# A change to a kernel

A Trainium2 kernel in raw Bass. Each change is traced through the code before it is run; then its result is given, and at the end why.

## The inputs

From the reference program:

~~~python
kernel_name = 'mk_gps_d2_gnn_r8_e9a270'
~~~

The reference program's inputs, by name, type and shape:

~~~text
x: float32 [1250, 512]
src: int32 [21250]
dst: int32 [21250]
L0_gnn_Wl1: float32 [512, 512]
L0_gnn_bl1: float32 [512]
L0_gnn_Wr1: float32 [512, 512]
L0_gnn_Wl2: float32 [512, 512]
L0_gnn_bl2: float32 [512]
L0_gnn_Wr2: float32 [512, 512]
L0_mix_Wq: float32 [512, 512]
L0_mix_Wk: float32 [512, 512]
L0_mix_Wv: float32 [512, 512]
L0_mix_W1: float32 [512, 512]
L0_mix_W2: float32 [512, 512]
L0_ffn_Wg: float32 [512, 8]
L0_ffn_bg: float32 [8]
L0_ffn_W1: float32 [8, 512, 256]
L0_ffn_b1: float32 [8, 256]
L0_ffn_W2: float32 [8, 256, 512]
L0_ffn_b2: float32 [8, 512]
L1_gnn_W1: float32 [512, 1024]
L1_gnn_b1: float32 [1024]
L1_gnn_W2: float32 [1024, 512]
L1_gnn_b2: float32 [512]
L1_mix_W_qk: float32 [1024, 512]
L1_ffn_ln_g: float32 [512]
L1_ffn_ln_b: float32 [512]
L1_ffn_Wq: float32 [512, 512]
L1_ffn_Wk: float32 [512, 512]
L1_ffn_Wv: float32 [512, 512]
L1_ffn_Wo: float32 [512, 512]
L1_ffn_qn_g: float32 [64]
L1_ffn_kn_g: float32 [64]
L1_ffn_gate_W: float32 [512, 8]
L1_ffn_gate_b: float32 [8]
L1_ffn_W1: float32 [8, 512, 256]
L1_ffn_b1: float32 [8, 256]
L1_ffn_W2: float32 [8, 256, 512]
L1_ffn_b2: float32 [8, 512]
~~~

## The kernel

This version passes the check below. Parts that the changes do not touch are left out, as marked.

~~~python
from contextlib import ExitStack
import concourse.bass as bass
from concourse import mybir
F32 = mybir.dt.float32
F32R = mybir.dt.float32r
BF16 = mybir.dt.bfloat16
F16 = mybir.dt.float16
I32 = mybir.dt.int32
ALU = mybir.AluOpType
ACT = mybir.ActivationFunctionType
AX_X = mybir.AxisListType.X
N = 1250
D = 512
TILE = 125
NT = N // TILE
FB = D // 128
CH = [(0, 500), (500, 500), (1000, 250)]
E = 8
HID = 256
HEADS, DH = 8, 64
# ... lines 21 to 29 left out
def build(nc, x, src, dst, L0_gnn_Wl1, L0_gnn_bl1, L0_gnn_Wr1, L0_gnn_Wl2, L0_gnn_bl2, L0_gnn_Wr2,
# ... lines 31 to 37 left out
    with ctx:
        def at(name, shape, dt, offset):
            return nc.alloc_sbuf_tensor_at(name, shape, dt, offset=offset)
# ... lines 41 to 45 left out
        class Pair:
            def __init__(self, name, shape, offset, size=None, lo_at=None):
                size = lo_at - offset if lo_at else size or 4 * width(shape[1:])
                self.hi = at(name + "_hi", shape, F32R, offset)
                self.hi32 = AsF32(self.hi)
                self.lo = at(name + "_lo", shape, F32R, offset + size)
                self.lo32 = at(name + "_was", shape, F32, offset + size)
# ... lines 53 to 57 left out
        BASE = 16512
        A0 = BASE
        SLOT = 20480
        S = [A0 + 50016 + SLOT * k for k in range(6)]
        WA0 = S[5] + SLOT
        WB0 = WA0 + 16384
        M0 = WB0 + 16384
        CNTB = at("CNTB", [128, N], F32, M0)
        ident = at("ident", [128, 128], F32, M0 + 5024)
# ... lines 67 to 70 left out
        cols = at("cols", [128, 40], F32, m + 128)
# ... lines 72 to 77 left out
        zero = at("zero", [128, 8], F32, m + 1088)
# ... lines 79 to 129 left out
        PS = ctx.enter_context(nc.psum_tensor("PS", [128, BANKS, 512], F32))
# ... lines 131 to 163 left out
        zT = Pair("zT", [128, FB, N], S[2], SLOT)
        h1T = Pair("h1T", [128, FB, N], S[1], lo_at=S[5])
        y3 = Pair("y3", [125, NT, D], S[4], lo_at=S[0])
# ... lines 167 to 169 left out
        b2B = at("b2B", [125, D], F32, S[1] + 12288)
        gt_ = at("gt", [125, D], F32, S[1] + 14336)
        hxT = Pair("hxT", [128, FB, N], S[2], SLOT)
        QA = at("QA", [128, HEADS, N], F32R, A0)
# ... lines 174 to 199 stand in the diff
        torch_w = {"Wl1": L0_gnn_Wl1, "Wr1": L0_gnn_Wr1, "Wl2": L0_gnn_Wl2, "Wr2": L0_gnn_Wr2,
                   "Wqk0": L1_mix_W_qk[0:D, :], "Wqk1": L1_mix_W_qk[D:2 * D, :]}
        WT = {k: dram("WT_" + k, (D, D)) for k in torch_w}
        xa = dram("x_mixed", (N, D))
        xb = dram("x_r2", (N, D))
        xc = dram("x_one", (N, D))
        xd = dram("x_two", (N, D))
        xe = dram("x_mix1", (N, D))
        xf = dram("x_three", (N, D))
        def sem(name):
            return ctx.enter_context(nc.semaphore(name))
        filled = [sem(f"filled{b}") for b in range(BANKS)]
        drained = [sem(f"drained{b}") for b in range(BANKS)]
        hi_done = sem("hi_done")
# ... lines 214 to 255 left out
        y3_hi, y3_ready = sem("y3_hi"), sem("y3_ready")
        b2_in, x3_sum = sem("b2_in"), sem("x3_sum")
        hx_hi, hx_ready = sem("hx_hi"), sem("hx_ready")
        v_hi, v_ready = sem("v_hi"), sem("v_ready")
# ... lines 260 to 269 stand in the diff
            assert key not in place
            place[key] = (bank_, uses[bank_])
        ring_at = [0]
        def plan_ring(keys, ring=tuple(range(BANKS))):
            for key in keys:
                plan(key, ring[ring_at[0] % len(ring)])
                ring_at[0] += 1
# ... lines 277 to 373 left out
                plan_ring([("pv", i - 3)])
        HX = [(f, c) for f in range(FB) for c in range(3)]
        PIECES = [(a, i, q) for i in range(NT) for a in range(2) for q in range(i // 4 + 1)]
        def piece_width(i, q):
# ... lines 378 to 385 stand in the diff
                    plan_ring([("p" + w, i)])
                if i >= 1:
# ... lines 388 to 394 stand in the diff
        CHUNKS = [(b, c) for b in range(FB) for c in range(3)]
        OPENS = [g for g, st in enumerate(STEPS) if st[2] == 0 and st[3] == 0]
        LAG = 3
        def last_key(c):
            return (CH[c][0] + CH[c][1]) // TILE - 1
# ... lines 400 to 429 stand in the diff
        def bank(key):
            return PS[:, place[key][0], :]
        def completed(eng, key, later=0):
            b, n = place[key]
            eng.wait_ge(filled[b], later + n)
        def carried(eng, key, later=0):
            b, n = place[key]
            eng.wait_ge(drained[b], later + n)
        def drain(ins, key):
            ins.then_inc(drained[place[key][0]], 1)
# ... lines 440 to 463 left out
        def unit_split(eng, name):
            eng.wait_ge(unit_ready, unit_no[name][2])
# ... lines 466 to 468 left out
        act_his, dve_los = [], []
        block = ctx.enter_context(nc.Block())
        @block.sync
        def _(sp):
# ... lines 473 to 650 left out
        def _(pool):
            steps = [0]
            def link(ins):
                steps[0] += 1
                ins.then_inc(pool_step, 1)
                pool.wait_ge(pool_step, steps[0])
# ... lines 657 to 666 left out
            def rounded(pair):
                was = pair.lo32[:]
                none = zero[0:was.shape[0], 0:1].broadcast_to((was.shape[0], was.shape[1] * was.shape[2]))\
                    .rearrange("p (b n) -> p b n", b=was.shape[1])
                return pool.tensor_tensor(pair.hi[:], was, none, ALU.add)
            def split(name):
                region, landed_, _ = unit_no[name]
# ... lines 674 to 677 left out
                pool.tensor_tensor(pair.lo[:], pair.lo32[:], pair.hi32[:], ALU.subtract).then_inc(unit_ready, 1)
# ... lines 679 to 697 left out
            def split_gate_weights(s):
                pool.wait_ge(moe_in[s], 48)
                for n, pair in enumerate((WgP[s], b2P[s])):
                    rounded(pair).then_inc(wg_hi, 1)
                    pool.wait_ge(wg_hi, 2 * s + n + 1)
                    pool.tensor_tensor(pair.lo[:], pair.lo32[:], pair.hi32[:], ALU.subtract).then_inc(wg_ready, 1)
            def split_experts(s):
                def part(e, e_, m):
# ... lines 706 to 710 left out
                    pool.tensor_tensor(pair.lo[:], pair.lo32[:], pair.hi32[:], ALU.subtract).then_inc(w_ready[m], 1)
# ... lines 712 to 723 left out
            def x_plus_acc(s, i):
                carried(pool, ("eo", s, 6, i))
                x_landed(pool, (("xm0", "xm1")[s], i))
                pool.tensor_tensor(xm[i % WIDE][:], xm[i % WIDE][:], acc[:, i, :], ALU.add).then_inc(x2_sum, 1)
# ... lines 728 to 741 left out
            for i in range(NT):
# ... lines 743 to 746 left out
                pool.tensor_tensor(kacc[:], kacc[:], kx[i % 3][:], ALU.add).then_inc(kacc_done, 1)
            completed(pool, ("kv", FB - 1))
            for i in range(NT):
                pool.tensor_tensor(xn2.lo32[:, i, :], xn2.hi32[:, i, :], xn2.lo[:, i, :].bitcast(F32), ALU.add)\
# ... lines 751 to 768 stand in the diff
                if part == "hi":
                    pool.wait_ge(wo_in, 16)
                    pool.tensor_tensor(Wo.hi[:, kb, :], Wo.lo32[:, kb, :], zero[:, 0:1].broadcast_to((128, D)),
                                       ALU.add).then_inc(wo_hi, 1)
                else:
# ... lines 774 to 793 stand in the diff
                x_plus_acc(1, i)
        @block.scalar
        def _(act):
            def hi(key, dst_, src_):
                completed(act, key)
                act_his.append(key)
                act.activation(dst_, src_, ACT.Copy).then_inc(hi_done, 1)
# ... lines 801 to 809 left out
            def work_hi(key):
                if key[0] == "wt":
                    _, w, ib = key
                    hi(key, {"k": WA, "2": W2T, "q": WB}[w].hi[:, ib, :], bank(key))
                elif key[0] == "mi":
                    b = key[1]
                    act.wait_ge(mi_sum, b + 1)
                    act.activation(MI.hi[:, b, :], MI.lo32[:, b, :], ACT.Copy).then_inc(mi_hi, 1)
# ... lines 818 to 820 left out
            for i in range(NT + 1):
                if i + 1 < NT:
                    ln_sqrt(0, i + 1)
                if i < NT:
                    act.wait_ge(ln_xnf, i + 1)
                    act.activation(xn.hi[:, i, :], xnf[i % 2][:], ACT.Copy).then_inc(ln_hi, 1)
# ... lines 827 to 830 left out
            def k_exp(b):
# ... lines 832 to 834 left out
                o_ = 8 * (b % 2)
# ... lines 836 to 840 left out
            for b in range(FB + 1):
                if b + 1 < FB:
                    k_exp(b + 1)
                if b < FB:
# ... lines 845 to 852 left out
                    drain(act.activation(c1f[:], bank(("c1", b)), ACT.Copy), ("c1", b))
                    hi(("c1t", b), c1[b % 2].hi[:], bank(("c1t", b)).rearrange("p (c d) -> p c d", c=FB))
                if b > 0:
                    carried(act, ("cx", b - 1))
                    act.activation(ctxp.hi[:, b - 1, :], cxt[:], ACT.Copy).then_inc(cx_hi, 1)
# ... lines 858 to 865 left out
            for i in range(NT):
                if i + 1 < NT:
                    q_exp(i + 1)
                for key in torch_after(i):
                    _, name, ib = key
# ... lines 871 to 874 left out
                    drain(act.activation(wout[n % 2][:, ib, :], bank(key), ACT.Copy), key)
# ... lines 876 to 988 left out
            for g in range(NQ):
# ... lines 990 to 994 left out
                for i in (2 * g, 2 * g + 1):
                    act.wait_ge(xs_scaled, i + 1)
                    act.activation(xn2.hi[:, i, :], xn2.lo32[:, i, :], ACT.Copy).then_inc(xs_hi, 1)
            for n, (f, c) in enumerate(HX):
                o, w = CH[c]
                carried(act, ("z", f, c))
                act.activation(zT.hi[:, f, o:o + w], zT.lo32[:, f, o:o + w], ACT.Copy).then_inc(z_hi, 1)
            x_stored(act, ("xq", NT - 2))
            x_stored(act, ("xq", NT - 1))
            for hf in range(2):
                for f, c in HX:
# ... lines 1006 to 1012 left out
                    act.activation(h1T.hi[:, f, o:o + w], h1T.lo32[:, f, o:o + w], ACT.Copy).then_inc(h1_hi, 1)
                for i in range(NT):
                    key = ("yy", hf, i)
                    if hf == 0:
                        completed(act, key)
                        drain(act.activation(y3.lo32[:, i, :], bank(key)[0:TILE, :], ACT.Copy,
                                             scale=dinc[:, i:i + 1]), key)
                    else:
                        carried(act, key)
                        act.activation(y3.hi[:, i, :], y3.lo32[:, i, :], ACT.Copy).then_inc(y3_hi, 1)
            def gained(i):
# ... lines 1024 to 1032 left out
                act.activation(hxT.hi[:, :, sl], hxT.lo32[:, :, sl], ACT.Copy).then_inc(hx_hi, 1)
            def v_out(i):
                completed(act, ("pv", i))
                drain(act.activation(V32[:, i, :], bank(("pv", i))[0:TILE, :], ACT.Copy), ("pv", i))
# ... lines 1037 to 1053 left out
            def roots(s, i):
                c = 8 * (i % 2)
                act.wait_ge(unit_sum, NT * s + i + 1)
                act.activation(cols[0:TILE, 16 + c:24 + c], cols[0:TILE, c:c + 8], ACT.Sqrt).then_inc(unit_root, 1)
            even, odd = slice(0, HEADS, 2), slice(1, HEADS, 2)
            up, down = slice(0, DH), slice(DH, 2 * DH)
            def transposed(w, i):
                return bank(("t" + w, i))[:, 0:FB * TILE].rearrange("p (b n) -> p b n", b=FB)
            for s, (w, dst_, gain) in enumerate((("q", QA, "qn_g"), ("k", KA, "kn_g"))):
# ... lines 1063 to 1065 left out
                for i in range(NT):
# ... lines 1067 to 1073 left out
                    act.activation(dst_[up, even, sl], t_[up], ACT.Copy, scale=g_[up])
                    act_his.append(key)
                    act.activation(dst_[down, odd, sl], t_[down], ACT.Copy, scale=g_[down]).then_inc(hi_done, 1)
                    if w == "k":
                        act.wait_ge(hi_done, len(act_his))
                        act.activation(KA[down, even, sl], KA32[up, even, sl], ACT.Copy)
                        act.activation(KA[up, odd, sl], KA32[down, odd, sl], ACT.Copy).then_inc(k_twice, 1)
            def used_by_v(eng, g):
                b, c, a, j = STEPS[g]
                if j == last_key(c):
# ... lines 1084 to 1121 stand in the diff
                hi(("wo", f, c), yT.hi[:, f, o:o + w], bank(("wo", f, c))[:, 0:w])
            hiddens(1, ACT.Gelu_apprx_tanh)
# ... lines 1124 to 1129 stand in the diff
                dve.wait_ge(dve_step, steps[0])
            def lo(key, dst_, src_, hi_):
                dve_los.append(key)
                dve.wait_ge(hi_done, len(dve_los))
                drain(dve.tensor_tensor(dst_, src_, hi_, ALU.subtract), key)
            def ln_stats(s, i, x_):
# ... lines 1136 to 1141 left out
                dve.tensor_scalar(st[:, 8:9], st[:, 7:8], EPS, None, ALU.add).then_inc(ln_var, 1)
            def ln_norm(s, i, x_, xnf_):
# ... lines 1144 to 1147 left out
                dve.tensor_scalar(xnf_, x_, st[:, 6:7], st[:, 10:11], ALU.subtract, ALU.mult).then_inc(ln_xnf, 1)
# ... lines 1149 to 1152 left out
            def work_lo(key):
                if key[0] == "wt":
                    _, w, ib = key
# ... lines 1156 to 1160 left out
                elif key[0] == "mi":
# ... lines 1162 to 1166 left out
                    dve.tensor_tensor(MI.lo32[:, b, sl], MI.lo32[:, b, sl], ident[:], ALU.add).then_inc(mi_sum, 1)
# ... lines 1168 to 1190 left out
            def k_maxs(b):
                o_ = 8 * (b % 2)
# ... lines 1193 to 1195 left out
                dve.tensor_reduce(cols[:, o_ + 3:o_ + 4], cols[:, o_:o_ + 3], AX_X, ALU.max,
                                  negate=True).then_inc(k_max, 1)
            k_maxs(0)
            for b in range(FB + 1):
                if b + 1 < FB:
                    k_maxs(b + 1)
                if b < FB:
# ... lines 1203 to 1208 left out
                    o_ = 8 * (b % 2)
# ... lines 1210 to 1225 left out
            def q_maxs(i):
                completed(dve, ("q", i))
                c = 16 + 4 * (i % 2)
                dve.tensor_reduce(cols[0:TILE, c:c + 1], bank(("q", i))[0:TILE, :], AX_X, ALU.max,
                                  negate=True).then_inc(q_max, 1)
# ... lines 1231 to 1549 left out
                drain(dve.scalar_tensor_tensor(out=xq[i % 2][:], in0=bank(("mx", i))[0:TILE, :],
                                               scalar=cols[0:TILE, c + 1:c + 2], in1=xq[i % 2][:],
                                               op0=ALU.mult, op1=ALU.add), ("mx", i))
# ... lines 1553 to 1574 left out
            for n, (f, c) in enumerate(HX):
# ... lines 1576 to 1579 left out
                drain(dve.tensor_tensor(z_, bank(key)[:, 0:w], CNTB[:, o:o + w], ALU.mult), key)
                dve.wait_ge(z_hi, n + 1)
                dve.tensor_tensor(zT.lo[:, f, o:o + w], z_, zT.hi32[:, f, o:o + w], ALU.subtract).then_inc(z_ready, 1)
            for hf in range(2):
                for n, (f, c) in enumerate(HX):
                    o, w = CH[c]
                    dve.wait_ge(h1_hi, hf * len(HX) + n + 1)
                    dve.tensor_tensor(h1T.lo[:, f, o:o + w], h1T.lo32[:, f, o:o + w], h1T.hi32[:, f, o:o + w],
                                      ALU.subtract).then_inc(h1_ready, 1)
                if hf == 0:
                    continue
                for i in range(NT):
# ... lines 1592 to 1598 left out
                    dve.tensor_tensor(y3.lo[:, i, :], y_, y3.hi32[:, i, :], ALU.subtract).then_inc(y3_ready, 1)
# ... lines 1600 to 1605 left out
            for i in range(NT + 1):
                if i < NT:
# ... lines 1608 to 1612 left out
                    dve.scalar_tensor_tensor(out=xg[i % WIDE][:], in0=gt_[:], scalar=0.0, in1=xg[i % WIDE][:],
                                             op0=ALU.max, op1=ALU.add).then_inc(x3_sum, 1)
# ... lines 1615 to 1629 left out
            def unit_sums(s, i):
# ... lines 1631 to 1636 left out
                dve.tensor_scalar(cols[0:TILE, c:c + 8], cols[0:TILE, c:c + 8], 1e-12, (1.0, 1.0 / DH)[s], ALU.add,
                                  ALU.mult).then_inc(unit_sum, 1)
            def unit_norm(s, w, i):
# ... lines 1640 to 1647 left out
                drain(dve.tensor_tensor(unit[i % 2][:].rearrange("p (h d) -> p h d", h=HEADS),
                                        bank(("p" + w, i))[0:TILE, :].rearrange("p (h d) -> p h d", h=HEADS),
                                        r.rearrange("p (h a) -> p h a", a=1).broadcast_to((TILE, HEADS, DH)),
                                        ALU.mult), ("p" + w, i))
            def max_part(key):
                b = key[1]
                if key[0] == "mx":
                    _, b, a, i, q = key
                    completed(dve, key)
                    ins = dve.tensor_reduce(chmax[:, a, i, q:q + 1], bank(key)[0:TILE, 0:piece_width(i, q)], AX_X,
                                            ALU.max)
                    drain(ins, key)
                    if key == ("mx", b, *PIECES[-1]):
# ... lines 1661 to 1674 stand in the diff
            dve.memset(chmax[:], -3e38).then_inc(att_ready, 1)
            for s, (w, gain) in enumerate((("q", "qn_g"), ("k", "kn_g"))):
                g_ = ccol[:, COL[gain]:COL[gain] + 1]
                unit_sums(s, 0)
                unit_norm(s, w, 0)
                for i in range(NT):
# ... lines 1681 to 1687 left out
                    dve.wait_ge(hi_done, len(dve_los))
                    if w == "q":
                        outs = (QA[down, even, sl], QA[up, odd, sl])
                        ins = (QA32[up, even, sl], QA32[down, odd, sl])
                    else:
                        outs = (KLO[up, :, sl], KLO[down, :, sl])
                        ins = (KA32[up, even, sl], KA32[down, odd, sl])
                    for a in range(2):
                        half = (up, down)[a]
                        last = dve.scalar_tensor_tensor(out=outs[a], in0=t_[half], scalar=g_[half], in1=ins[a],
                                                        op0=ALU.mult, op1=ALU.subtract)
                    drain(last, key)
                    if w == "k" and i >= 2:
# ... lines 1701 to 1752 stand in the diff
            logits_less_max(1)
            softmax_scale(1)
            dve.tensor_tensor(gate[:], ex[1][:], over(gred[1][:, 2, :]), ALU.mult).then_inc(gate_ready, 1)
            experts_added(1)
# ... lines 1757 to 1759 left out
        def _(pe):
            def mm3(out_, l, r, start, stop):
                pe.matmul(out_, l[0], r[0], start=start, stop=False)
                pe.matmul(out_, l[0], r[1], start=False, stop=False)
                return pe.matmul(out_, l[1], r[0], start=False, stop=stop)
            def opened(key, later=0):
                b, n = place[key]
                if n > 1:
                    pe.wait_ge(drained[b], later + (n - 1))
                return PS[:, b, :]
            def done(ins, key):
                ins.then_inc(filled[place[key][0]], 1)
            def of(p, *idx):
                return (p.hi[idx], p.lo[idx])
            al = slice(None)
            def blk(b, w=128):
                return slice(b * w, (b + 1) * w)
# ... lines 1777 to 1794 left out
            def work(key):
                if key[0] == "wt":
                    _, w, ib = key
# ... lines 1798 to 1897 left out
            def tile_counts(half, os, od, first, last):
                for j in range(NT):
                    o_ = PS[0:TILE, 3 * half + j // 4, blk(j % 4)]
# ... lines 1901 to 1985 left out
            def _(fast_):
# ... lines 1987 to 2001 left out
            def _(fast_):
# ... lines 2003 to 2116 left out
            def _(fast_):
# ... lines 2118 to 2134 left out
            def _(fast_):
# ... lines 2136 to 2145 left out
            def scores_for_max(key):
                if key[0] == "mx":
                    _, b, a, i, q = key
                    h = 2 * b + a
                    o = opened(key)[0:TILE]
                    w_ = piece_width(i, q)
                    even_w = w_ + w_ % 2
                    diagonal = q == i // 4
                    ins = pe.matmul(o[:, 0:even_w], QA[:, h, blk(i, TILE)], KA[:, h, 500 * q:500 * q + even_w],
                                    start=True, stop=not diagonal)
                    if diagonal:
                        ins = pe.matmul(o[:, w_ - TILE:w_], identb[0:TILE, 0:TILE], causal[:], start=False, stop=True)
                    done(ins, key)
                else:
                    _, b, c = key
                    o_, w_ = CH[c]
# ... lines 2162 to 2168 stand in the diff
                unit_split(pe, unit_)
                for i in range(NT + 1):
                    if i < NT:
                        product(("p" + w, i), opened(("p" + w, i))[0:TILE, :],
                                [(of(hxT, al, kb, blk(i, TILE)), of(W, al, kb, al)) for kb in range(FB)])
# ... lines 2174 to 2180 left out
                    if w == "k" and i >= 3:
                        carried(pe, ("tq", NT - 1))
                        pe.wait_ge(k_twice, i - 1)
                        for key in pieces_of(i - 3):
                            scores_for_max(key)
            def scores(g):
                b, c, a, j = STEPS[g]
                h = 2 * b + a
                q0 = CH[c][0]
                off, w = valid(c, j)
                key = ("sT", g)
                o = opened(key)[0:TILE]
# ... lines 2193 to 2207 stand in the diff
                key = ("ov", b, c, a)
# ... lines 2209 to 2245 stand in the diff
            for f, c in WO:
                o, w = CH[c]
                if f == 0:
                    pe.wait_ge(ot_ready, 3 * FB - 2 + c)
                product(("wo", f, c), opened(("wo", f, c))[:, 0:w],
                        [(of(Wo, al, kb, blk(f)), (OT[:, kb, 0, o:o + w], OT[:, kb, 1, o:o + w])) for kb in range(FB)])
# ... lines 2252 to 2264 left out
def kernel(**inputs):
# ... lines 2266 to 2271 left out
    for name in _INS:
        a = _np.ascontiguousarray(inputs[name])
        arrays[f"in_{name}_dram"] = a
        args.append(nc.dram_tensor(f"in_{name}_dram", a.shape, _mybir.dt.from_np(a.dtype), kind="ExternalInput").ap())
    args.append(nc.dram_tensor("out_0_dram", (N, D), _mybir.dt.float32, kind="ExternalOutput").ap())
# ... lines 2277 to 2279 left out
~~~

## The check

Each version is built for the chip and then run in the instruction-level simulator with its race detector on. The run must end, and the outputs must be finite and agree with the reference within bounds. A version can fail by a data race, a semaphore race, a deadlock, NaN or inf, wrong values, a read of memory that it has not written, or a refusal by the build. The simulator fills memory that was never written with NaN and refuses most reads of bytes that still belong to an earlier tile. The race detector takes semaphore waits and drains, with what follows from them, as order. Queue order serves between TensorE's matmuls and transposes, except in the row-tile case below; on another engine it does not order a compute instruction's write after an earlier compute instruction's read, whatever the distance. It also counts as data races, when nothing orders them, two engines on one PSUM bank and 32-partition quadrant, reads included; two matmuls from different row tiles of one tiling mode into one bank and quadrant; and two Pool instructions in which different Q7 cores both read or both write the same 16 partitions, the cores being counted from each operand's start partition. A wait on an engine's compute instruction covers its earlier compute instructions. Most reads of SBUF or PSUM bytes last written under another tensor's name are refused, padding included.

## Change 1, to the kernel above

~~~diff
--- before.py
+++ after.py
@@ -174,26 +174,25 @@
         QA32 = AsF32(QA)
         KA = at("KA", [128, HEADS, N], F32R, S[0])
         KA32 = AsF32(KA)
-        KLO = at("KLO", [128, FB, N], F32R, S[4])
+        KLO = at("KLO", [128, FB, N], F32R, S[4] + 64)
         V32 = at("V32", [125, NT, D], F32, S[5])
-        V = Pair("V", [125, NT, D], S[2], SLOT)
+        VROW, VHI, VLO, VEND = 10496, 128, 5248, 10368
+        VV = at("VV", [125, VROW], F32R, S[2] - 960)
         sqr = [at(f"sqr{r}", [125, D], F32, A0 + 40000 + 2048 * r) for r in range(2)]
         unit = [at(f"unit{r}", [125, D], F32, A0 + 44096 + 2048 * r) for r in range(2)]
         XA, XB = A0 + 40000, WB0
-        sel = at("sel", [128, 2, 128], F32R, XA)
-        rowmax = [at(f"rowmax{r}", [128, N], F32R, (M0, WA0 + 10048)[r]) for r in range(2)]
-        sacc = [at(f"sacc{a}", [125, 500], F32, XA + 1024 + 2016 * a) for a in range(2)]
+        QX = [at(f"QX{r}", [128, 2, 500], F32R, (M0, XA)[r]) for r in range(2)]
+        SUM = at("SUM", [128, 500], F32, XA + 4000)
         NP, NPT = 3, 4
         P = [at(f"P{r}", [125, 500], F32, WA0 + 2016 * r) for r in range(NP)]
-        QZ = [at(f"QZ{r}", [128, 2, 500], F32R, (XA + 5056, WA0 + 6048)[r]) for r in range(2)]
+        KLX = [at(f"KLX{r}", [128, 2, N], F32R, (WA0 + 6048, S[5])[r]) for r in range(2)]
         Wo = Pair("Wo", [128, FB, D], S[0])
         PT = [Pair(f"PT{r}", [125, 500], XB + 4032 * r, 2016) for r in range(NPT)]
         chmax = at("chmax", [125, 2, NT, 3], F32, XA + 9088)
-        negm = at("negm", [125, NT, 2], F32, XA + 9344)
-        ones64 = at("ones64", [125, DH], F32, XA + 9440)
+        negm = at("negm", [125, NT, 64], F32, XA + 6016)
         maskall = at("maskall", [125, 125], BF16, XA + 9696)
-        OT32 = at("OT32", [128, FB, N], F32, S[5])
         OT = at("OT", [128, FB, 2, N], F32R, A0)
+        OT32 = at("OT32", [128, FB, 2, N], F32, A0)
         yT = Pair("yT", [128, FB, N], S[2], SLOT)
         def dram(name, shape):
             return nc.dram_tensor(name, shape, F32, kind="Internal").ap()
@@ -260,10 +259,11 @@
         squared, unit_sum, unit_root, unit_done = (sem(n) for n in ("squared", "unit_sum", "unit_root", "unit_done"))
         k_twice = sem("k_twice")
         att_ready, max_found = sem("att_ready"), sem("max_found")
-        qz_zero, qz_ready = sem("qz_zero"), sem("qz_ready")
-        p_hi, p_ready, p_added, pt_used = sem("p_hi"), sem("p_ready"), sem("p_added"), sem("pt_used")
+        qx_zero, qx_own, klx_ready, vv_ends = sem("qx_zero"), sem("qx_own"), sem("klx_ready"), sem("vv_ends")
+        sums_out, inverted = sem("sums_out"), sem("inverted")
+        p_hi, p_ready, pt_used = sem("p_hi"), sem("p_ready"), sem("pt_used")
         wo_in, wo_hi, wo_ready = sem("wo_in"), sem("wo_hi"), sem("wo_ready")
-        ot_whole, ot_hi, ot_ready = sem("ot_whole"), sem("ot_hi"), sem("ot_ready")
+        ot_hi, ot_ready = sem("ot_hi"), sem("ot_ready")
         place, uses = {}, [0] * BANKS
         def plan(key, bank_):
             uses[bank_] += 1
@@ -378,8 +378,6 @@
             return min(4, i + 1 - 4 * q) * TILE
         def pieces_of(i):
             return [("mx", 0, *p) for p in PIECES if p[1] == i]
-        def max_work(b):
-            return [("mx", b, *p) for p in PIECES] + [("mt", b, c) for c in range(3)]
         for w in ("q", "k"):
             for i in range(NT + 1):
                 if i < NT:
@@ -388,7 +386,7 @@
                     plan_ring([("t" + w, i - 1)])
                 if w == "k" and i >= 3:
                     plan_ring(pieces_of(i - 3))
-        plan_ring(pieces_of(NT - 2) + pieces_of(NT - 1) + [("mt", 0, c) for c in range(3)])
+        plan_ring(pieces_of(NT - 2) + pieces_of(NT - 1) + [("mt", 0, 0)])
         STEPS = [(b, c, a, j) for b in range(FB) for c in range(3) for a in range(2)
                  for j in range((CH[c][0] + CH[c][1]) // TILE)]
         PER_PAIR = len(STEPS) // FB
@@ -400,30 +398,35 @@
         def valid(c, j):
             o, w = CH[c]
             return (2 * TILE if TILE * j - o >= 2 * TILE else 0), w
-        def chunk_after(g):
-            if g >= LAG:
-                b, c, a, j = STEPS[g - LAG]
+        def ended(g, ago):
+            g -= ago + LAG
+            if 0 <= g < len(STEPS):
+                b, c, a, j = STEPS[g]
                 if a == 1 and j == last_key(c):
-                    return (b, c)
+                    return 3 * b + c
+            return None
+        def pieces_at(g):
+            b, at_ = g // PER_PAIR + 1, g % PER_PAIR
+            first = at_ + at_ // 6
+            return [("mx", b, *p) for p in PIECES[first:first + 1 + (at_ % 6 == 5)]] if 0 <= g and b < FB else []
+        def tops_at(g):
+            for n in range(1, len(OPENS)):
+                if g == (OPENS[n - 1] + 3 if n % 3 else OPENS[n] - 8):
+                    return n
             return None
         ring_at[0] = 0
         ov_no = [0]
-        between = []
         for g in range(len(STEPS) + LAG):
             if g < len(STEPS):
                 plan(("sT", g), g % 3)
-                if g % PER_PAIR == 0 and STEPS[g][0] + 1 < FB:
-                    between = max_work(STEPS[g][0] + 1)
             if g >= LAG:
                 b, c, a, j = STEPS[g - LAG]
                 if j == 0:
                     plan(("ov", b, c, a), 4 + ov_no[0] % 3)
                     ov_no[0] += 1
-                if a == 1 and j == last_key(c):
-                    plan_ring([("ss", b, c)], (3, 7))
-            if between and not chunk_after(g - 1):
-                plan_ring([between.pop(0)], (3, 7))
-        assert not between
+            plan_ring(pieces_at(g), (3, 7))
+            if tops_at(g):
+                plan_ring([("mt", *CHUNKS[tops_at(g)])], (3, 7))
         WO = [(f, c) for c in range(3) for f in range(FB)]
         plan_ring([("wo", f, c) for f, c in WO])
         plan_moe(1)
@@ -751,18 +754,51 @@
                     .then_inc(xs_whole, 1)
             for name in ("gW1a", "gW2a", "gW1b", "gW2b", "aWv", "aWq", "aWk"):
                 split(name)
+            up, down = slice(0, DH), slice(DH, 2 * DH)
+            def k_frame(r):
+                link(pool.memset(KLX[r][down, 0, :].bitcast(F32), 0.0))
+                link(pool.memset(KLX[r][up, 1, :].bitcast(F32), 0.0))
+                link(pool.memset(KLX[r][DH:DH + 1, 0, :].bitcast(F32), 1.0))
+                link(pool.memset(KLX[r][0:1, 1, :].bitcast(F32), 1.0))
+            def k_own(b):
+                link(pool.tensor_copy(KLX[b % 2][up, 0, :], KLO[up, b, :].bitcast(F32)))
+                pool.tensor_copy(KLX[b % 2][down, 1, :], KLO[down, b, :].bitcast(F32)).then_inc(klx_ready, 1)
+                pool.wait_ge(klx_ready, b + 1)
+            def q_frame(r):
+                link(pool.memset(QX[r][down, 0, :].bitcast(F32), 0.0))
+                pool.memset(QX[r][up, 1, :].bitcast(F32), 0.0).then_inc(qx_zero, 1)
+                pool.wait_ge(qx_zero, r + 1)
+            def q_own(n):
+                b, c = CHUNKS[n]
+                o, w = CH[c]
+                if n >= 2:
+                    completed(pool, ("sT", OPENS[n - 1] - 1))
+                link(pool.tensor_copy(QX[n % 2][up, 0, 0:w], QA32[up, 2 * b, o:o + w]))
+                pool.tensor_copy(QX[n % 2][down, 1, 0:w], QA32[down, 2 * b + 1, o:o + w]).then_inc(qx_own, 1)
+                pool.wait_ge(qx_own, n + 1)
+            completed(pool, ("pq", NT - 1))
+            k_frame(0)
+            q_frame(0)
             completed(pool, ("tk", NT - 1))
-            for r in range(2):
-                link(pool.memset(QZ[r][DH:128, 0, :].bitcast(F32), 0.0))
-                link(pool.memset(QZ[r][0:DH, 1, :].bitcast(F32), 0.0))
-            link(pool.memset(rowmax[0][:].bitcast(F32), 0.0))
-            pool.memset(rowmax[1][:].bitcast(F32), 0.0).then_inc(qz_zero, 1)
-            pool.wait_ge(qz_zero, 1)
+            carried(pool, ("tk", NT - 1))
+            k_own(0)
+            q_own(0)
+            q_frame(1)
+            q_own(1)
+            for at_, value in ((0, 1.0), (64, 0.0), (VEND, 1.0), (VEND + 64, 0.0)):
+                ins = pool.memset(VV[:, at_:at_ + 64].bitcast(F32), value)
+            ins.then_inc(vv_ends, 1)
+            pool.wait_ge(vv_ends, 1)
             none = zero[0:TILE, 0:1].broadcast_to((TILE, D))
             for i in range(NT):
-                pool.tensor_tensor(V.hi[:, i, :], V32[:, i, :], none, ALU.add).then_inc(v_hi, 1)
+                hi_ = VV[:, VHI + D * i:VHI + D * i + D]
+                pool.tensor_tensor(hi_, V32[:, i, :], none, ALU.add).then_inc(v_hi, 1)
                 pool.wait_ge(v_hi, i + 1)
-                pool.tensor_tensor(V.lo[:, i, :], V32[:, i, :], V.hi32[:, i, :], ALU.subtract).then_inc(v_ready, 1)
+                pool.tensor_tensor(VV[:, VLO + D * i:VLO + D * i + D], V32[:, i, :], hi_.bitcast(F32), ALU.subtract)\
+                    .then_inc(v_ready, 1)
+            pool.wait_ge(v_ready, NT)
+            k_frame(1)
+            k_own(1)
             wo_work = [(part, kb) for kb in range(FB) for part in ("hi", "lo")]
             def split_wo(n):
                 part, kb = wo_work[n]
@@ -774,20 +810,13 @@
                     pool.wait_ge(wo_hi, kb + 1)
                     pool.tensor_tensor(Wo.lo[:, kb, :], Wo.lo32[:, kb, :], Wo.hi32[:, kb, :], ALU.subtract)\
                         .then_inc(wo_ready, 1)
-            for g, (b, c, a, j) in enumerate(STEPS):
-                carried(pool, ("sT", g))
-                off, w = valid(c, j)
-                if j == 0:
-                    if (b, c) != (0, 0):
-                        completed(pool, ("ss", *((b, c - 1) if c else (b - 1, 2))))
-                    pool.tensor_tensor(sacc[a][:, 0:w], P[g % NP][:, 0:w], zero[0:TILE, 0:1].broadcast_to((TILE, w)),
-                                       ALU.add).then_inc(p_added, 1)
-                else:
-                    pool.wait_ge(p_added, g)
-                    pool.tensor_tensor(sacc[a][:, off:w], sacc[a][:, off:w], P[g % NP][:, off:w], ALU.add)\
-                        .then_inc(p_added, 1)
-                if b == FB - 1 and (g % PER_PAIR) % 4 == 3 and (g % PER_PAIR) // 4 < len(wo_work):
-                    split_wo((g % PER_PAIR) // 4)
+            for n in range(2, len(CHUNKS)):
+                q_own(n)
+                if n % 3 == 0 and n // 3 + 1 < FB:
+                    completed(pool, ("sT", OPENS[n] - 1))
+                    k_own(n // 3 + 1)
+            for n in range(len(wo_work)):
+                split_wo(n)
             split_gate_weights(1)
             split_experts(1)
             for i in range(NT):
@@ -1084,38 +1113,50 @@
                     completed(eng, ("ov", b, c, a))
                 else:
                     eng.wait_ge(pt_used, sum(st[3] < last_key(st[1]) for st in STEPS[:g + 1]))
+            def sums(n):
+                b, c = CHUNKS[n]
+                o, w = CH[c]
+                for a in range(2):
+                    completed(act, ("ov", b, c, a))
+                    if n > 0:
+                        carried(act, ("ov", *CHUNKS[n - 1], a))
+                act.activation(SUM[up, 0:w], bank(("ov", b, c, 0))[down, 0:w], ACT.Copy)
+                act.activation(SUM[down, 0:w], bank(("ov", b, c, 1))[up, 0:w], ACT.Copy).then_inc(sums_out, 1)
             def out_hi(n):
                 b, c = CHUNKS[n]
                 o, w = CH[c]
-                act.wait_ge(ot_whole, n + 1)
-                act.activation(OT[:, b, 0, o:o + w], OT32[:, b, o:o + w], ACT.Copy).then_inc(ot_hi, 1)
-            def q_alone(n):
+                for a in range(2):
+                    carried(act, ("ov", b, c, a))
+                act.activation(OT[:, b, 0, o:o + w], OT32[:, b, 1, o:o + w], ACT.Copy).then_inc(ot_hi, 1)
+            def tops(n):
                 b, c = CHUNKS[n]
-                o, w = CH[c]
+                key = ("mt", b, c)
+                w = CH[c][1]
+                completed(act, key)
                 if n >= 2:
                     completed(act, ("sT", OPENS[n - 1] - 1))
-                for a, half in enumerate((up, down)):
-                    ins = act.activation(QZ[n % 2][half, a, 0:w], QA32[half, 2 * b + a, o:o + w], ACT.Copy)
-                ins.then_inc(qz_ready, 1)
-            completed(act, ("tk", NT - 1))
-            act.wait_ge(hi_done, len(act_his))
-            q_alone(0)
+                act.wait_ge(qx_zero, n % 2 + 1)
+                act.activation(QX[n % 2][DH:DH + 1, 0, 0:w], bank(key)[0:1, 0:w], ACT.Copy)
+                drain(act.activation(QX[n % 2][0:1, 1, 0:w], bank(key)[32:33, 0:w], ACT.Copy), key)
+            tops(0)
             for g, (b, c, a, j) in enumerate(STEPS):
                 key = ("sT", g)
                 off, w = valid(c, j)
                 completed(act, key)
-                if g in OPENS and OPENS.index(g) + 1 < len(OPENS):
-                    q_alone(OPENS.index(g) + 1)
                 if g >= NP:
                     act.wait_ge(p_ready, g - NP + 1)
-                    act.wait_ge(p_added, g - NP + 1)
                 drain(act.activation(P[g % NP][:, off:w], bank(key)[0:TILE, off:w], ACT.Exp), key)
                 carried(act, key)
                 if g >= NPT:
                     used_by_v(act, g - NPT)
                 act.activation(PT[g % NPT].hi[:, off:w], P[g % NP][:, off:w], ACT.Copy).then_inc(p_hi, 1)
-                if (b, c) != (0, 0) and (a, j) == (1, 1):
-                    out_hi(3 * b + c - 1)
+                if tops_at(g - 1):
+                    tops(tops_at(g - 1))
+                if ended(g, 1) is not None:
+                    sums(ended(g, 1))
+                if ended(g, 7) is not None:
+                    out_hi(ended(g, 7))
+            sums(len(CHUNKS) - 1)
             out_hi(len(CHUNKS) - 1)
             for f, c in WO:
                 o, w = CH[c]
@@ -1124,6 +1165,8 @@
         @block.vector
         def _(dve):
             steps = [0]
+            def blk(t, w=TILE):
+                return slice(t * w, (t + 1) * w)
             def link(ins):
                 steps[0] += 1
                 ins.then_inc(dve_step, 1)
@@ -1661,14 +1704,8 @@
                         carried(dve, key)
                         if b > 0:
                             completed(dve, ("mt", b - 1, 2))
-                        dve.tensor_reduce(negm[:].rearrange("p t a -> p a t"), chmax[:], AX_X, ALU.max,
-                                          negate=True).then_inc(max_found, 1)
-                else:
-                    _, b, c = key
-                    o, w = CH[c]
-                    completed(dve, key)
-                    dve.wait_ge(max_found, b + 1)
-                    drain(dve.tensor_copy(rowmax[b % 2][0:2, o:o + w], bank(key)[0:2, 0:w]), key)
+                        dve.tensor_reduce(negm[:].rearrange("p t (a z) -> p a t z", a=2)[:, :, :, 0], chmax[:], AX_X,
+                                          ALU.max, negate=True).then_inc(max_found, 1)
             even, odd = slice(0, HEADS, 2), slice(1, HEADS, 2)
             up, down = slice(0, DH), slice(DH, 2 * DH)
             completed(dve, ("a3", NT - 1))
@@ -1701,52 +1738,51 @@
                         dve.wait_ge(att_ready, 1)
                         for key in pieces_of(i - 2):
                             max_part(key)
+            def invert(n, t):
+                b, c = CHUNKS[n]
+                dve.wait_ge(sums_out, n + 1)
+                if t < CH[c][1] // TILE:
+                    dve.reciprocal(SUM[:, blk(t)], SUM[:, blk(t)]).then_inc(inverted, 1)
+            def inverted_by(n):
+                return sum(CH[c][1] // TILE for _, c in CHUNKS[:n + 1])
+            def divide(n):
+                b, c = CHUNKS[n]
+                o, w = CH[c]
+                dve.wait_ge(inverted, inverted_by(n))
+                for a, half in enumerate((up, down)):
+                    key = ("ov", b, c, a)
+                    drain(dve.tensor_tensor(OT32[half, b, 1, o:o + w], bank(key)[half, 0:w], SUM[half, 0:w], ALU.mult),
+                          key)
             def out_lo(n):
-                b, c = n // 3, n % 3
+                b, c = CHUNKS[n]
                 o, w = CH[c]
                 dve.wait_ge(ot_hi, n + 1)
-                dve.tensor_tensor(OT[:, b, 1, o:o + w], OT32[:, b, o:o + w], OT[:, b, 0, o:o + w].bitcast(F32),
+                dve.tensor_tensor(OT[:, b, 1, o:o + w], OT32[:, b, 1, o:o + w], OT[:, b, 0, o:o + w].bitcast(F32),
                                   ALU.subtract).then_inc(ot_ready, 1)
-            def chunk_out(b, c):
-                o, w = CH[c]
-                completed(dve, ("ss", b, c))
-                if (b, c) == (0, 0):
-                    dve.wait_ge(v_ready, NT)
-                drain(dve.reciprocal(OT32[:, b, o:o + w], bank(("ss", b, c))[:, 0:w]), ("ss", b, c))
-                carried(dve, ("ss", b, c))
-                for a, half in enumerate((up, down)):
-                    key = ("ov", b, c, a)
-                    completed(dve, key)
-                    drain(dve.tensor_tensor(OT32[half, b, o:o + w], OT32[half, b, o:o + w], bank(key)[half, 0:w],
-                                            ALU.mult), key)
-                carried(dve, ("ov", b, c, 0))
-                carried(dve, ("ov", b, c, 1))
-                dve.memset(cols[:, 36:37], 0.0).then_inc(ot_whole, 1)
             completed(dve, ("tk", NT - 1))
-            dve.memset(ones64[:], 1.0)
             dve.memset(maskall[:], -1e30)
-            dve.tensor_copy(sel[:], ident[:, 0:2].rearrange("p (a n) -> p a n", n=1).broadcast_to((128, 2, 128)))                .then_inc(att_ready, 1)
-            dve.wait_ge(qz_zero, 1)
-            for key in pieces_of(NT - 2) + pieces_of(NT - 1) + [("mt", 0, c) for c in range(3)]:
+            dve.memset(negm[:], 0.0).then_inc(att_ready, 1)
+            dve.wait_ge(att_ready, 2)
+            for key in pieces_of(NT - 2) + pieces_of(NT - 1):
                 max_part(key)
-            between, asked = [], []
             for g, (b, c, a, j) in enumerate(STEPS):
                 off, w = valid(c, j)
-                if g % PER_PAIR == 0 and b + 1 < FB:
-                    between = max_work(b + 1)
-                if asked:
-                    max_part(asked.pop())
-                if between and not chunk_after(g - 1):
-                    asked.append(between.pop(0))
+                for key in pieces_at(g - 1):
+                    max_part(key)
                 dve.wait_ge(p_hi, g + 1)
                 dve.tensor_tensor(PT[g % NPT].lo[:, off:w], P[g % NP][:, off:w], PT[g % NPT].hi32[:, off:w],
                                   ALU.subtract).then_inc(p_ready, 1)
-                if (b, c) != (0, 0) and (a, j) == (1, 2):
-                    out_lo(3 * b + c - 1)
-                if chunk_after(g):
-                    chunk_out(*chunk_after(g))
-            chunk_out(FB - 1, 2)
-            out_lo(3 * FB - 1)
+                for ago in range(2, 6):
+                    if ended(g, ago) is not None:
+                        invert(ended(g, ago), ago - 2)
+                if ended(g, 6) is not None:
+                    divide(ended(g, 6))
+                if ended(g, 8) is not None:
+                    out_lo(ended(g, 8))
+            for t in range(4):
+                invert(len(CHUNKS) - 1, t)
+            divide(len(CHUNKS) - 1)
+            out_lo(len(CHUNKS) - 1)
             for f, c in WO:
                 o, w = CH[c]
                 lo(("wo", f, c), yT.lo[:, f, o:o + w], bank(("wo", f, c))[:, 0:w], yT.hi32[:, f, o:o + w])
@@ -2162,7 +2198,7 @@
                     pe.wait_ge(max_found, b + 1)
                     o = opened(key)
                     for t in range(w_ // TILE):
-                        ins = pe.transpose(o[0:2, blk(t, TILE)], negm[:, o_ // TILE + t, :], ident[0:TILE, 0:TILE])
+                        ins = pe.transpose(o[0:33, blk(t, TILE)], negm[:, o_ // TILE + t, 0:33], ident[0:TILE, 0:TILE])
                     done(ins, key)
             pe.wait_ge(hx_ready, NT)
             for w, unit_, W in (("q", "aWq", WA), ("k", "aWk", WB)):
@@ -2193,15 +2229,22 @@
                 qs = slice(q0 + off, q0 + w)
                 pe.matmul(o[:, off:w], KA[:, h, blk(j, TILE)], QA[:, h, qs], start=True, stop=False)
                 n = CHUNKS.index((b, c))
-                pe.wait_ge(qz_ready, n + 1)
-                pe.matmul(o[:, off:w], KLO[:, b, blk(j, TILE)], QZ[n % 2][:, a, off:w], start=False, stop=False)
                 d = TILE * j - q0
-                ins = pe.matmul(o[:, off:w], sel[:, a, 0:TILE], rowmax[b % 2][:, qs], start=False, stop=d < 0)
+                if j == 0:
+                    pe.wait_ge(klx_ready, b + 1)
+                    pe.wait_ge(qx_own, n + 1)
+                    carried(pe, ("mt", b, c))
+                ins = pe.matmul(o[:, off:w], KLX[b % 2][:, a, blk(j, TILE)], QX[n % 2][:, a, off:w], start=False,
+                                stop=d < 0)
                 if d >= 0:
                     if d > off:
                         pe.matmul(o[:, off:d], maskall[:], identb[0:TILE, 0:TILE], start=False, stop=False)
                     ins = pe.matmul(o[:, d:d + TILE], causal[:], identb[0:TILE, 0:TILE], start=False, stop=True)
                 done(ins, key)
+            def v_and_end(part, a, h, j):
+                v_ = (VHI, VLO)[part] + D * j + DH * h
+                first, second = ((v_, VEND + DH * part), (DH * part, v_))[a]
+                return bass.AP(VV, first, [[VROW, TILE], [second - first, 2], [1, DH]])
             def product_with_v(g):
                 b, c, a, j = STEPS[g]
                 off, w = valid(c, j)
@@ -2209,37 +2252,25 @@
                 pe.wait_ge(p_ready, g + 1)
                 pe.wait_ge(v_ready, j + 1)
                 o = opened(key) if j == 0 else bank(key)
-                ins = mm3(o[:, off:w], of(V, al, j, blk(b)), of(PT[g % NPT], al, slice(off, w)), j == 0,
-                          j == last_key(c))
+                ins = mm3(o[:, off:w], (v_and_end(0, a, 2 * b + a, j), v_and_end(1, a, 2 * b + a, j)),
+                          of(PT[g % NPT], al, slice(off, w)), j == 0, j == last_key(c))
                 if j < last_key(c):
                     ins.then_inc(pt_used, 1)
                     return
                 done(ins, key)
-                if a == 0:
-                    return
-                pe.wait_ge(p_added, g + 1)
-                o = opened(("ss", b, c))
-                for a_ in range(2):
-                    ins = pe.matmul(o[DH * a_:DH * a_ + DH, 0:w], ones64[:], sacc[a_][:, 0:w], start=True, stop=True)
-                done(ins, ("ss", b, c))
             pe.wait_ge(k_twice, NT)
             carried(pe, ("tk", NT - 1))
-            for key in pieces_of(NT - 2) + pieces_of(NT - 1) + [("mt", 0, c) for c in range(3)]:
+            for key in pieces_of(NT - 2) + pieces_of(NT - 1) + [("mt", 0, 0)]:
                 scores_for_max(key)
             pe.wait_ge(att_ready, 2)
-            pe.wait_ge(qz_zero, 1)
-            between = []
-            for g, (b, c, a, j) in enumerate(STEPS):
-                if g % PER_PAIR == 0:
-                    for c_ in range(3):
-                        carried(pe, ("mt", b, c_))
-                    if b + 1 < FB:
-                        between = max_work(b + 1)
+            for g in range(len(STEPS)):
                 scores(g)
                 if g >= LAG:
                     product_with_v(g - LAG)
-                if between and not chunk_after(g - 1):
-                    scores_for_max(between.pop(0))
+                for key in pieces_at(g):
+                    scores_for_max(key)
+                if tops_at(g):
+                    scores_for_max(("mt", *CHUNKS[tops_at(g)]))
             for g in range(len(STEPS) - LAG, len(STEPS)):
                 product_with_v(g)
             pe.wait_ge(wo_ready, FB)
~~~

### Trace

1. The hunks in order.
 - Layout: KLO moves 64 bytes up. V becomes VV (one [125, 10496] buffer). sel, rowmax, sacc, QZ and ones64 go. QX, SUM, KLX and a 64-wide negm come. OT32 becomes an fp32 name over OT.
 - Semaphores: qx_zero, qx_own, klx_ready, vv_ends, sums_out and inverted replace the qz, p_added and ot_whole ones.
 - Plan: `ended`, `pieces_at`, `tops_at`; the "ss" keys vanish; "ov" keeps `4 + ov_no[0] % 3`.
 - Pool: frames and own halves of KLX/QX, VV ends, V split; the row-sum loop goes.
 - Scalar: `sums`, `out_hi`, `tops`, placed by lags.
 - Vector: `invert`, `divide`, `out_lo`, placed by lags; negm memset.
 - TensorE: 33-row transposes of negm, one merged KLX×QX matmul, V with a block of ones beside it.

2. Layout. S[0]=66528, S[2]=107488, S[4]=148448, S[5]=168928, WA0=189408.
 - KA ends at 66528+40000=106528, which is S[2]-960, the start of VV. VV is 41984 bytes and ends at 148512, which is S[4]+64, the start of KLO. KLO ends at 168512, below S[5].
 - Inside XA: QX1 0–4000, SUM 4000–6000, negm 6016–8576, chmax 9088–9328, maskall 9696–9946, limit 10016.
 - KLX0 is WA0+6048 to +16048. The layout is disjoint where it must be.

3. Algebra of the merged matmul. For a=0, KLX has K-low of head 2b in partitions 0–63 and a 1.0 row at 64. QX has Q-high in 0–63 and the negated maximum at row 64. For a=1 the halves swap and the row is 0. `pe.transpose(o[0:33, ...], negm[:, ..., 0:33], ...)` puts head a=0 on row 0 and a=1 on row 32, since negm is viewed as `(a z)` with z=32. `tops` reads rows 0 and 32:33. The other columns of negm come from `dve.memset(negm[:], 0.0)`, so nothing unwritten is read.

4. V with ones. For a=0, `first, second` are v_ and VEND+64·part: V in output rows 0–63, sums in 64–127. The high part has ones (VEND=1.0) and the low part zeros. For a=1 the start is 64·part (1.0 at 0, 0.0 at 64), then v_. The sums sit in rows 0–63 of a=1 and 64–127 of a=0, which is what `sums` reads crosswise. Values agree.

5. Reuse of KLX and QX. `q_own(n)` waits for `("sT", OPENS[n-1]-1)`, the last score of chunk n-2. `k_own(2)` runs at n=3 after sT of OPENS[3]-1=43, the last step of b=0. KLX1 overlays V32, and `pool.wait_ge(v_ready, NT)` precedes `k_frame(1)`. Closed by those waits.

6. Pool core overlap: `k_frame(0)` now follows `completed(pool, ("pq", NT - 1))`, where the first half-partition memset formerly followed `("tk", NT - 1)`. The last aWk split writes partitions 64–127 with cores 4–7, while the memset starting at 64 uses cores 0–3. TensorE waits for aWk only after the q loop, so pq does not order that split. The Trainium skill says consecutive Pool instructions are no barrier between cores. Line 679, right after the split, is left out and might hold a wait; this stays possible, not certain.

7. SUM hazards. `sums(n)` waits `carried` on both "ov" keys of chunk n-1, which `divide(n-1)` drains after reading SUM. `invert` waits sums_out, and `divide` waits inverted. Ordered.

8. Drains of the "ov" banks. The only `drain` on an "ov" key is now in `divide`, called at `ended(g, 6)`. With `g -= ago + LAG` and LAG=3, a chunk whose last step is e is divided in the Vector iteration g=e+9, after `dve.wait_ge(p_hi, g + 1)`, that is, p_hi ≥ e+10. Formerly `chunk_after` gave iteration e+3. Is e+9 soon enough for three banks?

9. Bank sequence. The ov numbers are chunk 0: 0,1; chunk 1: 2,3; chunk 2: 4,5; chunk 3: 6,7. Banks are 4+no%3: no 4 → 5, no 5 → 6, no 6 → 4, no 7 → 5. So ("ov",1,0,1), no 7, reuses the bank of ("ov",0,2,0), no 4, and `opened` waits until no 4 is drained. The score keys use banks 0–2 and `pieces_at`/`tops_at` keys use 3 and 7, so no other drain supplies the count.

10. Step numbers. Chunk lengths per a are 4, 8 and 10, so PER_PAIR=44. Chunk 2 ends at e=43. Chunk 3 has a=0 at steps 44–47 and a=1, j=0 at step 48.
 - TensorE iteration g=51 issues scores(51), then product_with_v(48). There `o = opened(key) if j == 0` waits for the drain of no 4.
 - That drain is in `divide(2)`, at Vector iteration 52, which first waits p_hi ≥ 53.
 - Increment 53 of p_hi is Scalar's step 52, after `completed(act, ("sT", 52))`.
 - sT 52 comes from scores(52), in TensorE iteration 52, behind the blocked wait of iteration 51 on the same queue.

11. Does anything break the loop? Scalar's `sums(2)` runs at ended(g,1), g=47, so the sums are ready. `invert` runs at g=45+3=48 to 51, and is not what blocks. `divide` has no earlier call; the calls outside the loop serve the last chunk only. Semaphore waits on TensorE hold its later instructions, and scores(52) is later in the program. The cycle TensorE → Vector → Scalar → TensorE stands.

12. Earlier transitions. Into chunk 1 (c=1), a=1 opens at e+9, product iteration e+12, past the divide at e+9: fine. Into chunk 2 (c=2), a=1 opens at e+11, product iteration e+14: fine. Only a c=0 chunk, with four steps per head, has its product at e+8, one iteration before the divide. The first such chunk follows chunk 2.

13. Weighing. The deadlock at step 51 of the attention loop follows from printed lines and holds on every schedule. The Pool core overlap of step 6 comes earlier but depends on an omitted line. The arithmetic, layout and frames hold. The forecast is a hang: TensorE waits for a bank that Vector can drain only after a later score.

Verdict before the run: it deadlocks (chance of passing: 4 in 100).

### Result

The version was refused by the build.

~~~text
AssertionError: matmul: the stationary operand (lhsT) lowers to [[10496, 125], [10240, 2], [1, 64]], which must be a [K, M] pattern with exactly one free dimension (got 3 dims including the partition dim); slice or rearrange lhsT so its free dims merge (the compiler back end: "RHS AP can only have one free dimension")
  line 1795, in build: @block.tensor
  line 2269, in _: product_with_v(g - LAG)
  line 2255, in product_with_v: ins = mm3(o[:, off:w], (v_and_end(0, a, 2 * b + a, j), v_and_end(1, a, 2 * b + a, j)),
  line 1798, in mm3: pe.matmul(out_, l[0], r[0], start=start, stop=False)
~~~

## Trying a fix

The refusal concerns the stationary operand of `mm3`'s first matmul. `v_and_end` builds `[[VROW, TILE], [second - first, 2], [1, DH]]`: 125 partitions of row 10496, then two blocks 10240 apart, then 64 elements. For head 0, key tile 0, `VEND - VHI` is 10368 - 128 = 10240. That gap cannot merge with the 64, so two free dimensions remain where one is allowed. The change's `bass.AP` line set it off. Here V and its end block get separate operands on disjoint output halves; side-by-side copies of all heads at once would outgrow VV. The removed row-sum matmul shows fp32 operands writing 64 rows at either half. KLX and negm slices have one free dimension. Steps 9 to 12 also show a hang behind this refusal: dividing one iteration earlier cures it. Step 6's Pool overlap is likely, so a wait goes there.

~~~diff
--- before.py
+++ after.py
@@ -778,4 +778,5 @@
                 pool.wait_ge(qx_own, n + 1)
             completed(pool, ("pq", NT - 1))
+            pool.wait_ge(unit_ready, unit_no["aWk"][2])
             k_frame(0)
             q_frame(0)
@@ -1776,6 +1777,6 @@
                     if ended(g, ago) is not None:
                         invert(ended(g, ago), ago - 2)
-                if ended(g, 6) is not None:
-                    divide(ended(g, 6))
+                if ended(g, 5) is not None:
+                    divide(ended(g, 5))
                 if ended(g, 8) is not None:
                     out_lo(ended(g, 8))
@@ -2242,8 +2243,6 @@
                     ins = pe.matmul(o[:, d:d + TILE], causal[:], identb[0:TILE, 0:TILE], start=False, stop=True)
                 done(ins, key)
-            def v_and_end(part, a, h, j):
-                v_ = (VHI, VLO)[part] + D * j + DH * h
-                first, second = ((v_, VEND + DH * part), (DH * part, v_))[a]
-                return bass.AP(VV, first, [[VROW, TILE], [second - first, 2], [1, DH]])
+            def v_block(at_):
+                return VV[:, at_:at_ + DH].bitcast(F32)
             def product_with_v(g):
                 b, c, a, j = STEPS[g]
@@ -2253,6 +2252,13 @@
                 pe.wait_ge(v_ready, j + 1)
                 o = opened(key) if j == 0 else bank(key)
-                ins = mm3(o[:, off:w], (v_and_end(0, a, 2 * b + a, j), v_and_end(1, a, 2 * b + a, j)),
-                          of(PT[g % NPT], al, slice(off, w)), j == 0, j == last_key(c))
+                at_ = D * j + DH * (2 * b + a)
+                own = o[DH * a:DH * a + DH, off:w]
+                other = o[DH * (1 - a):DH * (1 - a) + DH, off:w]
+                p_big = PT[g % NPT].hi[:, off:w].bitcast(F32)
+                p_small = PT[g % NPT].lo[:, off:w].bitcast(F32)
+                end_ = v_block((VEND, 0)[a])
+                pe.matmul(other, end_, p_big, start=j == 0, stop=False)
+                pe.matmul(other, end_, p_small, start=False, stop=j == last_key(c))
+                ins = mm3(own, (v_block(VHI + at_), v_block(VLO + at_)), (p_big, p_small), j == 0, j == last_key(c))
                 if j < last_key(c):
                     ins.then_inc(pt_used, 1)
~~~

Each stationary block is now 64 contiguous columns, and the two halves accumulate in different quadrants, so neither start flag clears the other. After chunk 2 the divide falls in Vector iteration 51, which needs only score 51, issued before TensorE waits. The last `invert` call precedes it in that iteration. The Pool wait asks for a split already issued. The risks are an operand rule for these fp32 views or another hidden race in left-out code; the traced waits favour a pass. Chance of passing: 72 in 100.

The patched version passed the check.

The pass confirms that the build accepts the 64-column blocks and that the traced hang did not occur; it was not run on a chip. The patch cures the refusal but gives up the joined operand and F32R in this product. The "only" is too strong: `divide` also waits for `inverted`, which rests on the last product of chunk 2, issued in TensorE iteration 46 and so ahead of the wait as well. The Pool wait guesses at line 679, and neither it nor the earlier divide was tested alone.

## Why change 1 failed

The rule that decides is the message's own: a stationary operand has one free dimension, so runs merge only where the outer step equals the inner run's length. Before the change, `of(V, al, j, blk(b))` took 128 adjacent columns, both heads of a pair, and the sums had their own `ones64[:]` operand. Neither had a second free dimension.

On a chip. The build refuses this version, so no program exists and nothing reaches a chip.

The trace in hindsight. Step 4 went wrong. It computed which columns `v_and_end` selects and closed with "Values agree", assuming that TensorE accepts two separated 64-wide runs as one stationary operand. The other stationary operands printed, such as `KA[:, h, blk(j, TILE)]` or `of(Wo, al, kb, blk(f))`, are plain runs, which marked this one as new.

Step 13 therefore forecast the hang, though the build stops before any program exists. Steps 9 to 12 do hold by count, but that hang was never run. The patched version avoids it: `divide(2)` comes in Vector iteration 51 and waits for p_hi 52, whose score TensorE issues before product 48.

Step 6's possible Pool overlap was not run either. The patched version covers it with a wait on `unit_ready`, which may repeat an order that a left-out line already gives.

To carry over. When a change builds a matmul's stationary operand from a hand-made access pattern, write out its [step, count] list and check that everything after the partition dim merges into one free dimension, besides checking that it selects the right values.
